# A change to a kernel

A Trainium2 kernel in Tile for eight cores. Each change is traced through the code before it is run; then its result is given, and at the end why.

## The inputs

From the reference program:

~~~python
kernel_name = 'mk_conv_preact_d2_conv_nchw512_13c884'
~~~

The reference program's inputs, by name, type and shape, before any split over the cores:

~~~text
x: bfloat16 [8, 512, 32, 32]
L0_conv_cv1_w: bfloat16 [512, 512, 1, 1]
L0_conv_cv1_bn: bfloat16 [4, 512]
L0_conv_cv2_w: bfloat16 [512, 1024, 1, 1]
L0_conv_cv2_bn: bfloat16 [4, 512]
L0_conv_m_cv1_w: bfloat16 [2, 256, 256, 3, 3]
L0_conv_m_cv1_bn: bfloat16 [2, 4, 256]
L0_conv_m_qkv_w: bfloat16 [2, 768, 256, 1, 1]
L0_conv_m_rw: bfloat16 [2, 1, 4, 64, 1, 32]
L0_conv_m_rh: bfloat16 [2, 1, 4, 64, 32, 1]
L0_conv_m_cv2_w: bfloat16 [2, 256, 256, 1, 1]
L0_conv_m_cv2_bn: bfloat16 [2, 4, 256]
L1_conv_conv_w: bfloat16 [512, 32, 3, 3]
L1_conv_bn1_gamma: bfloat16 [512]
L1_conv_bn1_beta: bfloat16 [512]
L1_conv_bn2_gamma: bfloat16 [512]
L1_conv_bn2_beta: bfloat16 [512]
L1_conv_prelu_a: bfloat16 [512]
~~~

## The kernel

This version passes the check below.

~~~python
from concourse import mybir
from concourse.libnrt import PhysicalAddress
from concourse.replica_groups import get_dma_mask_from_physical, logical_to_physical_core_id
import concourse.bass as bass
dt = mybir.dt
AF = mybir.ActivationFunctionType
ALU = mybir.AluOpType
AX = mybir.AxisListType
ET = mybir.EngineType
F32, F16, BF, I32 = dt.float32, dt.float16, dt.bfloat16, dt.int32
GROUPS = [list(range(8))]
def input_shard_spec():
    return {"x": (("core_a", "core_b", "hbm"), None, None, None)}
def kernel(tc, ins, outs):
    nc = tc.nc
    V, S, G, T, SY = nc.vector, nc.scalar, nc.gpsimd, nc.tensor, nc.sync
    out = outs[0]
    x_in = ins["x"]
    from contextlib import ExitStack
    with ExitStack() as es:
        pool = es.enter_context(tc.sbuf_pool(name="sb", bufs=1))
        work = es.enter_context(tc.sbuf_pool(name="wk", bufs=2))
        pph = ExitStack()
        pp = pph.enter_context(tc.psum_pool(name="ps", bufs=2))
        phase = ExitStack()
        ppool = phase.enter_context(tc.sbuf_pool(name="ph", bufs=1))
        def sb(shape, d, name):
            return pool.tile(shape, d, name=name)
        def pb(shape, d, name):
            return ppool.tile(shape, d, name=name)
        def mm(shape=(128, 512), d=F32, name="mm"):
            return pp.tile(list(shape), d, name=name, tag="mm")
        def big(name="big"):
            return pp.tile([128, 2, 512], F32, name=name, tag="S")
        manual = ExitStack()
        manual.enter_context(tc.manual_schedule(engines={ET.Pool}))
        xb = [sb([128, 1024], BF, f"xb{c}") for c in range(4)]
        xv = x_in[:, :, :, :].rearrange("o (c p) h w -> c p (o h w)", p=128)
        for c in range(4):
            (SY if c % 2 == 0 else S).dma_start(out=xb[c][:], in_=xv[c])
        cv1n = pb([128, 4, 512], BF, "cv1n")
        idb = sb([128, 128], BF, "idb")
        idh = sb([128, 128], F16, "idh")
        G.memset(idb[:], 0.0)
        G.affine_select(out=idb[:], in_=idb[:], pattern=[[-1, 128]], compare_op=ALU.not_equal, fill=1.0, base=0, channel_multiplier=1)
        g16 = sb([128, 128], F32, "g16")
        G.memset(g16[:], 1.0 / 16)
        G.affine_select(out=g16[:], in_=g16[:], pattern=[[-16, 8], [0, 16]], compare_op=ALU.is_ge, fill=0.0, base=0, channel_multiplier=1)
        G.affine_select(out=g16[:], in_=g16[:], pattern=[[16, 8], [0, 16]], compare_op=ALU.is_ge, fill=0.0, base=15, channel_multiplier=-1)
        ones = sb([128, 1], F32, "ones")
        G.memset(ones[:], 1.0)
        pw = sb([128, 16], F32, "pw")
        G.memset(pw[:], -0.5)
        ph5 = sb([128, 16], F32, "ph5")
        G.memset(ph5[:], 0.5)
        pm = sb([128, 2], F32, "pm")
        G.memset(pm[:, 0:1], -0.5)
        G.memset(pm[:, 1:2], -1.0)
        prm = sb([21, 512], BF, "prm")
        mcn = [pb([128, 2, 256 * 9], BF, f"mcn{i}") for i in range(2)]
        qkn = [pb([128, 6, 256], BF, f"qkn{i}") for i in range(2)]
        m2n = [pb([128, 2, 256], BF, f"m2n{i}") for i in range(2)]
        rwn = [pb([128, 2, 32], BF, f"rwn{i}") for i in range(2)]
        rhn = [pb([128, 2, 32], BF, f"rhn{i}") for i in range(2)]
        cv2n = pb([128, 4, 1024], BF, "cv2n")
        l1n = sb([128, 4, 288], BF, "l1n")
        SY.dma_start(out=cv1n[:], in_=ins["L0_conv_cv1_w"][:, :, :, :].rearrange("(b p) c h w -> p b (c h w)", p=128))
        G.dma_start(out=prm[0:4, :], in_=ins["L0_conv_cv1_bn"][:, :])
        G.dma_start(out=prm[4:8, :], in_=ins["L0_conv_cv2_bn"][:, :])
        G.dma_start(out=prm[8:16, 0:256], in_=ins["L0_conv_m_cv1_bn"][:, :, :].rearrange("i r c -> (i r) c"))
        G.dma_start(out=prm[8:16, 256:512], in_=ins["L0_conv_m_cv2_bn"][:, :, :].rearrange("i r c -> (i r) c"))
        for k, nm in enumerate(["bn1_gamma", "bn1_beta", "bn2_gamma", "bn2_beta", "prelu_a"]):
            G.dma_start(out=prm[16 + k:17 + k, :], in_=ins["L1_conv_" + nm][:].rearrange("(o c) -> o c", o=1))
        mv_ = ins["L0_conv_m_cv1_w"][:, :, :, :, :].rearrange("i (b p) c h w -> i b p (c h w)", p=128)
        for i in range(2):
            for b in range(2):
                (S if i == 0 and b == 1 else SY).dma_start(out=mcn[i][:, b, :], in_=mv_[i, b])
            SY.dma_start(out=qkn[i][:], in_=ins["L0_conv_m_qkv_w"][i].rearrange("(b p) c h w -> p b (c h w)", p=128))
            SY.dma_start(out=rwn[i][:], in_=ins["L0_conv_m_rw"][i].rearrange("o (b e) d h w -> (e d) b (o h w)", b=2))
            SY.dma_start(out=rhn[i][:], in_=ins["L0_conv_m_rh"][i].rearrange("o (b e) d h w -> (e d) b (o h w)", b=2))
            SY.dma_start(out=m2n[i][:], in_=ins["L0_conv_m_cv2_w"][i].rearrange("(b p) c h w -> p b (c h w)", p=128))
        SY.dma_start(out=cv2n[:], in_=ins["L0_conv_cv2_w"][:, :, :, :].rearrange("(b p) c h w -> p b (c h w)", p=128))
        SY.dma_start(out=l1n[:], in_=ins["L1_conv_conv_w"][:, :, :, :].rearrange("(b p) c h w -> p b (c h w)", p=128))
        V.tensor_copy(idh[:], idb[:])
        def rsqrt(dst, v, n):
            G.tensor_tensor(dst, v, pw[:, 0:n], ALU.pow)
        def chan_stats(dst, src_halves, name):
            st = work.tile([128, 2, 6], F32, name=name + "st", tag=name + "st")
            for k, s_ in enumerate(src_halves):
                V.bn_stats(st[:, k, :], s_)
            V.bn_aggr(dst, st[:].rearrange("p a b -> p (a b)"))
        cnt = [0]
        def evac(dst, src, eng=None):
            if eng == "act":
                S.copy(dst, src)
            else:
                V.tensor_copy(dst, src)
        def transposes(dst, srcs, ident=None, d=BF, eng=None):
            n = len(srcs)
            p = mm((128, 8, 128), d, name="tp")
            for k, s_ in enumerate(srcs):
                T.transpose(p[:, k, :], s_, (ident or idb)[:])
            evac(dst, p[:, 0:n, :].rearrange("p a b -> p (a b)"), eng)
        cv1T = pb([128, 4, 512], BF, "cv1T")
        def prep_cv1(half, eng):
            p = mm((128, 8, 128), BF, name="tp")
            for kb in range(4):
                for q in range(2):
                    T.transpose(p[:, kb * 2 + q, :], cv1n[:, half * 2 + q, kb * 128:(kb + 1) * 128], idb[:])
            evac(cv1T[:, :, half * 256:(half + 1) * 256], p[:].rearrange("p (a b) c -> p a (b c)", a=4), eng)
        def silu(dst, ps, blk, st, add=None, uact=False, x=False):
            sc, bi = SC[:, blk, st:st + 1], BI[:, blk, st:st + 1]
            shp = [128] + list(ps.shape[1:])
            t = work.tile(shp, F32, name="slt", tag="slt", bufs=2)
            u = work.tile(shp, F32, name="slu", tag="slu", bufs=2)
            S.activation(t[:], ps, AF.Tanh, scale=sc, bias=bi)
            if uact:
                S.activation(u[:], ps, AF.Identity, scale=sc, bias=bi)
            else:
                V.tensor_scalar(u[:], ps, sc, bi, ALU.mult, ALU.add)
            if add is None:
                V.scalar_tensor_tensor(dst, t[:], 1.0, u[:], ALU.add, ALU.mult)
            else:
                w = work.tile(shp, F16, name="slw", tag="slw", bufs=2)
                V.scalar_tensor_tensor(w[:], t[:], 1.0, u[:], ALU.add, ALU.mult)
                V.tensor_tensor(dst, w[:], add, ALU.add)
        mcT = [pb([128, 18, 256], BF, f"mcT{i}") for i in range(2)]
        qkT = [pb([128, 2, 768], BF, f"qkT{i}") for i in range(2)]
        m2T = [pb([128, 2, 256], BF, f"m2T{i}") for i in range(2)]
        rr = [pb([128, 2, 32, 32], F16, f"rr{i}") for i in range(2)]
        def conv_parts(i, engs):
            nat = mcn[i][:].rearrange("p b (c t) -> p b c t", t=9)
            fs = []
            for n, q0 in enumerate(range(0, 18, 4)):
                qs = range(q0, min(18, q0 + 4))
                def f(qs=qs, n=n):
                    transposes(mcT[i][:, qs[0]:qs[-1] + 1, :].rearrange("p a b -> p (a b)"),
                               [nat[:, mb, (q // 9) * 128:(q // 9 + 1) * 128, q % 9] for q in qs for mb in range(2)], eng=engs[n % len(engs)])
                fs.append((0.55, f))
            return fs
        def rest_parts(i, eng=None):
            def fq(kb):
                transposes(qkT[i][:, kb, :], [qkn[i][:, mb, kb * 128:(kb + 1) * 128] for mb in range(6)], eng=eng)
            def fm():
                transposes(m2T[i][:].rearrange("p a b -> p (a b)"), [m2n[i][:, mb, kb * 128:(kb + 1) * 128] for kb in range(2) for mb in range(2)], eng=eng)
            return [(0.4, lambda: fq(0)), (0.4, lambda: fq(1)), (0.3, fm)]
        def rr_sum(i, e=None):
            for b in range(2):
                (e or G).tensor_tensor(rr[i][:, b], rwn[i][:, b, :].rearrange("p (o w) -> p o w", o=1).to_broadcast([128, 32, 32]),
                                rhn[i][:, b, :].rearrange("p (h o) -> p h o", o=1).to_broadcast([128, 32, 32]), ALU.add)
        mv = sb([128, 4, 3], F32, "mv")
        rsum = sb([128, 2], F32, "rsum")
        junk = work.tile([128, 1024], BF, name="junk", tag="pt", bufs=3)
        S.activation(junk[:], xb[3][:], AF.Square, accum_out=rsum[:, 1:2])
        junk = work.tile([128, 1024], BF, name="junk", tag="pt", bufs=3)
        S.activation(junk[:], xb[3][:], AF.Copy, accum_out=rsum[:, 0:1])
        for c in range(3):
            chan_stats(mv[:, c, 0:2], [xb[c][:, 0:512], xb[c][:, 512:1024]], "gs")
        V.tensor_scalar(mv[:, 3, 0:2], rsum[:], 1.0 / 1024, None, ALU.mult)
        sqm = sb([128, 3, 1], F32, "sqm")
        V.tensor_tensor(sqm[:], mv[:, 0:3, 0:1], mv[:, 0:3, 0:1], ALU.mult)
        V.tensor_tensor(mv[:, 0:3, 1:2], mv[:, 0:3, 1:2], sqm[:], ALU.add)
        gp = mm((128, 4, 3), name="gp")
        T.matmul(gp[:, :, 0:2], lhsT=g16[:], rhs=mv[:, :, 0:2], start=True, stop=True)
        gm = sb([128, 4, 2], F32, "gm")
        V.tensor_copy(gm[:], gp[:, :, 0:2])
        gv = sb([128, 4], F32, "gv")
        V.tensor_tensor(gv[:], gm[:, :, 0], gm[:, :, 0], ALU.mult)
        V.tensor_tensor(gv[:], gm[:, :, 1], gv[:], ALU.subtract)
        V.tensor_scalar(gv[:], gv[:], 0.0, 1e-5, ALU.max, ALU.add)
        gr = sb([128, 4], F32, "gr")
        rsqrt(gr[:], gv[:], 4)
        gb = sb([128, 4], F32, "gb")
        V.scalar_tensor_tensor(gb[:], gm[:, :, 0], -1.0, gr[:], ALU.mult, ALU.mult)
        hx = pb([128, 4, 1024], F16, "hx")
        for hf in range(2):
            for c in range(4):
                sl = slice(hf * 512, (hf + 1) * 512)
                if c == 3:
                    S.activation(hx[:, c, sl], xb[c][:, sl], AF.Identity, scale=gr[:, c:c + 1], bias=gb[:, c:c + 1])
                else:
                    V.tensor_scalar(hx[:, c, sl], xb[c][:, sl], gr[:, c:c + 1], gb[:, c:c + 1], ALU.mult, ALU.add)
        prep_cv1(1, "act")
        ppt = mm((128, 4, 32), BF, name="ppt")
        for b in range(4):
            T.transpose(ppt[:, b, 0:21], prm[:, b * 128:(b + 1) * 128], idb[0:21, 0:21])
        PT = sb([128, 4, 21], F32, "PT")
        V.tensor_copy(PT[:], ppt[:, :, 0:21])
        bnv = PT[:, :, 0:16].rearrange("p b (s r) -> p b s r", r=4)
        vv = sb([128, 4, 4], F32, "vv")
        V.tensor_scalar(vv[:], bnv[:, :, :, 3], 1e-3, None, ALU.add)
        SC = sb([128, 4, 4], F32, "SC")
        G.tensor_tensor(SC[:, :, 0], vv[:, :, 0], pw[:, 0:4], ALU.pow)
        G.tensor_tensor(SC[:, :, 1:4], vv[:, :, 1:4], pw[:, 0:12].rearrange("p (a b) -> p a b", a=4), ALU.pow)
        BI = sb([128, 4, 4], F32, "BI")
        V.scalar_tensor_tensor(SC[:], SC[:], 0.5, bnv[:, :, :, 0], ALU.mult, ALU.mult)
        V.tensor_tensor(vv[:], bnv[:, :, :, 2], SC[:], ALU.mult)
        V.scalar_tensor_tensor(BI[:], bnv[:, :, :, 1], 0.5, vv[:], ALU.mult, ALU.subtract)
        c0 = conv_parts(0, ["act", None])
        r0 = rest_parts(0, "act")
        for _, f in c0:
            f()
        y0 = sb([128, 2, 2, 512], F16, "y0")
        yp = [sb([128, 2, 34, 34], F16, f"yp{k}") for k in range(2)]
        y3 = sb([128, 2, 2, 512], F16, "y3")
        for k in range(2):
            G.memset(yp[k][:, :, 0, :], 0.0)
            G.memset(yp[k][:, :, 33, :], 0.0)
            G.memset(yp[k][:, :, 1:33, 0:1], 0.0)
            G.memset(yp[k][:, :, 1:33, 33:34], 0.0)
        def win(t, b, r0, n, dy=1, dx=1):
            return t[:, b, r0 + dy:r0 + dy + n, dx:dx + 32]
        def rows(t, b, hf, dy=1, dx=1):
            return win(t, b, hf * 16, 16, dy, dx)
        def r32(ap):
            return ap.rearrange("p (r w) -> p r w", w=32)
        def cv1(mb, hf, ps):
            for kb in range(4):
                T.matmul(ps, lhsT=cv1T[:, kb, mb * 128:(mb + 1) * 128], rhs=hx[:, kb, hf * 512:(hf + 1) * 512], start=kb == 0, stop=kb == 3)
            if mb < 2:
                silu(y0[:, mb, hf, :], ps, mb, 0)
            else:
                silu(rows(yp[0], mb - 2, hf), r32(ps), mb, 0)
        for mb in (2, 3):
            ps = big("c1")
            for hf in range(2):
                cv1(mb, hf, ps[:, hf, :])
        z = pb([128, 2, 1024], F16, "z")
        qt = pb([128, 2, 1024], F16, "qt")
        kt = pb([128, 2, 1024], F16, "kt")
        vt = pb([128, 8, 4, 65], F16, "vt")
        G.memset(vt[:, :, :, 64:65], 1.0)
        on = pb([128, 8, 256], F16, "on")
        oT = pb([128, 2, 1024], F16, "oT")
        den = sb([128, 2, 32], F32, "den")
        def conv_group(i, mb, ps, r0, n):
            k = 0
            for kb in range(2):
                for tp in range(9):
                    T.matmul(ps, lhsT=mcT[i][:, kb * 9 + tp, mb * 128:(mb + 1) * 128],
                             rhs=win(yp[i], kb, r0, n, tp // 3, tp % 3), start=k == 0, stop=k == 17)
                    k += 1
            silu(z[:, mb, r0 * 32:(r0 + n) * 32], ps, mb, 2 + i)
        def q_half(i, b, hf):
            ps = mm(name="q")
            for kb in range(2):
                T.matmul(ps[:], lhsT=qkT[i][:, kb, b * 128:(b + 1) * 128], rhs=z[:, kb, hf * 512:(hf + 1) * 512], start=kb == 0, stop=kb == 1)
            S.copy(qt[:, b, hf * 512:(hf + 1) * 512], ps[:])
        def k_half(i, b, hf):
            ps = mm(name="k")
            for kb in range(2):
                T.matmul(ps[:], lhsT=qkT[i][:, kb, 256 + b * 128:256 + (b + 1) * 128], rhs=z[:, kb, hf * 512:(hf + 1) * 512], start=kb == 0, stop=kb == 1)
            V.tensor_tensor(kt[:, b, hf * 512:(hf + 1) * 512], ps[:], rr[i][:, b, hf * 16:(hf + 1) * 16, :].rearrange("p a b -> p (a b)"), ALU.add)
        def v_pair(i, jp):
            ps = mm((128, 2, 256), name="vps")
            for e in range(2):
                jb = jp * 2 + e
                for kb in range(2):
                    T.matmul(ps[:, e, :], lhsT=z[:, kb, jb * 128:(jb + 1) * 128], rhs=qkT[i][:, kb, 512:768], start=kb == 0, stop=kb == 1)
            V.tensor_copy(vt[:, jp * 2:jp * 2 + 2, :, 0:64], ps[:].rearrange("p e (h d) -> p e h d", h=4))
        def conv_top(i):
            for mb in range(2):
                ps = big("cva")
                conv_group(i, mb, ps[:, 0, 0:480], 0, 15)
        def conv_rest(i):
            ps = [big("cvb") for mb in range(2)]
            for mb in range(2):
                conv_group(i, mb, ps[mb][:, 0, 0:256], 15, 8)
            conv_group(i, 0, ps[0][:, 1, 0:288], 23, 9)
            for b in range(2):
                k_half(i, b, 0)
                q_half(i, b, 0)
            conv_group(i, 1, ps[1][:, 1, 0:288], 23, 9)
            v_pair(i, 0)
            v_pair(i, 1)
        fillers = []
        credit = [0.0]
        def fill(amount):
            credit[0] += amount
            while fillers and credit[0] >= 0:
                c_, f = fillers.pop(0)
                credit[0] -= c_
                f()
            if not fillers:
                credit[0] = min(credit[0], 0.0)
        def normalize(i, ih, b, o):
            for e in range(2):
                h = b * 2 + e
                oc = work.tile([128, 4, 65], F32, name="oc", tag="oc", bufs=2)
                V.tensor_copy(oc[:], o[e][:])
                dsl = den[:, i, ih * 16 + h * 4:ih * 16 + h * 4 + 4]
                G.tensor_copy(dsl, oc[:, :, 64])
                rc = work.tile([128, 4], F32, name="rc", tag="rc")
                V.reciprocal(rc[:], oc[:, :, 64])
                V.tensor_tensor(on[:, ih * 4:ih * 4 + 4, h * 64:(h + 1) * 64], oc[:, :, 0:64],
                                rc[:].rearrange("p (a o) -> p a o", o=1).to_broadcast([128, 4, 64]), ALU.mult)
        def back(i, ih, c):
            p = mm((128, 4, 128), F16, name="otp")
            for k in range(4):
                T.transpose(p[:, k, :], on[:, ih * 4 + k, c * 128:(c + 1) * 128], idh[:])
            V.tensor_copy(oT[:, c, ih * 512:(ih + 1) * 512], p[:].rearrange("p a b -> p (a b)"))
        def m2(i, ih, mb):
            ps = mm(name="m2")
            for kb in range(2):
                T.matmul(ps[:], lhsT=m2T[i][:, kb, mb * 128:(mb + 1) * 128], rhs=oT[:, kb, ih * 512:(ih + 1) * 512], start=kb == 0, stop=kb == 1)
            dst = rows(yp[1], mb, ih) if i == 0 else r32(y3[:, mb, ih, :])
            silu(dst, r32(ps[:]), 2 + mb, 2 + i, add=rows(yp[i], mb, ih))
        def attention(i, hooks):
            steps = [(ih, b, jb) for ih in range(2) for b in range(2) for jb in range(8)]
            pend = []
            o = {}
            for t in range(len(steps) + 1):
                if t < len(steps):
                    ih, b, jb = steps[t]
                    s_ = big("s")
                    for e in range(2):
                        T.matmul(s_[:, e, :], lhsT=kt[e * 64:(e + 1) * 64, b, jb * 128:(jb + 1) * 128],
                                 rhs=qt[e * 64:(e + 1) * 64, b, ih * 512:(ih + 1) * 512], start=True, stop=True)
                    p = work.tile([128, 2, 512], BF, name="pt", tag="pt", bufs=3)
                    S.activation(p[:], s_[:], AF.Exp, scale=0.125)
                    pend.append(p)
                for f in hooks.get(t, []):
                    f()
                if t:
                    ih, b, jb = steps[t - 1]
                    p = pend.pop(0)
                    if jb == 0:
                        o = [pp.tile([128, 4, 65], F32, name=f"o{e}", tag="o") for e in range(2)]
                    for e in range(2):
                        for ib in range(4):
                            T.matmul(o[e][:, ib, :], lhsT=p[:, e, ib * 128:(ib + 1) * 128], rhs=vt[:, jb, b * 2 + e, :],
                                     start=jb == 0 and ib == 0, stop=jb == 7 and ib == 3, skip_group_check=True)
                    if jb == 7:
                        normalize(i, ih, b, o)
                if t < len(steps):
                    fill(0.37)
        def exact(i, ih, b):
            for e in range(2):
                h = b * 2 + e
                for ib in range(ih * 4, ih * 4 + 4):
                    s_ = big("s")
                    for jh in range(2):
                        T.matmul(s_[:, jh, :], lhsT=qt[e * 64:(e + 1) * 64, b, ib * 128:(ib + 1) * 128],
                                 rhs=kt[e * 64:(e + 1) * 64, b, jh * 512:(jh + 1) * 512], start=True, stop=True)
                    mx = work.tile([128, 2], F32, name="mx", tag="mx")
                    V.tensor_reduce(mx[:, 0:1], s_[:].rearrange("p a b -> p (a b)"), axis=AX.X, op=ALU.max)
                    V.tensor_scalar(mx[:, 1:2], mx[:, 0:1], -0.125, None, ALU.mult)
                    p = work.tile([128, 8, 128], F16, name="pe", tag="pe", bufs=1)
                    sm = work.tile([128, 2], F32, name="sm", tag="sm")
                    S.activation(p[:].rearrange("p a b -> p (a b)"), s_[:].rearrange("p a b -> p (a b)"), AF.Exp, scale=0.125, bias=mx[:, 1:2], accum_out=sm[:, 0:1])
                    V.reciprocal(sm[:, 1:2], sm[:, 0:1])
                    tp = mm((128, 8, 128), F16, name="ptp")
                    for jb in range(8):
                        T.transpose(tp[:, jb, :], p[:, jb, :], idh[:])
                    pT = work.tile([128, 8, 128], F16, name="peT", tag="peT", bufs=1)
                    V.tensor_copy(pT[:], tp[:])
                    o = pp.tile([128, 65], F32, name="oe", tag="o")
                    for jb in range(8):
                        T.matmul(o[:], lhsT=pT[:, jb, :], rhs=vt[:, jb, h, :], start=jb == 0, stop=jb == 7)
                    V.tensor_scalar(on[:, ib, h * 64:(h + 1) * 64], o[:, 0:64], sm[:, 1:2], None, ALU.mult)
        def slow_block(i):
            conv_top(i)
            conv_rest(i)
            for b in range(2):
                k_half(i, b, 1)
                q_half(i, b, 1)
            v_pair(i, 2)
            v_pair(i, 3)
            for ih in range(2):
                for b in range(2):
                    exact(i, ih, b)
                for c in range(2):
                    back(i, ih, c)
                for mb in range(2):
                    m2(i, ih, mb)
        sw = sb([128, 4, 1], F32, "sw")
        eps2 = sb([128, 4, 1], F32, "eps2")
        wm = sb([128, 4, 2], F32, "wm")
        wab = sb([128, 4, 1], F32, "wab")
        bdT = [sb([128, 9, 128], BF, f"bdT{cb}") for cb in range(4)]
        bds = [pb([128, 9, 128], BF, f"bd{cb}") for cb in range(2)]
        def l1_stats(cb):
            st = work.tile([128, 6], F32, name="wst", tag="wst")
            V.bn_stats(st[:], l1n[:, cb, :])
            V.bn_aggr(wm[:, cb, :], st[:])
            wc = work.tile([128, 288], F32, name="wc", tag="wc", bufs=1)
            V.tensor_scalar(wc[:], l1n[:, cb, :], wm[:, cb, 0:1], None, ALU.subtract)
            V.tensor_reduce(wab[:, cb, :], wc[:], axis=AX.X, op=ALU.add, apply_absolute_value=True)
            bd = bds[cb % 2]
            if cb < 2:
                G.memset(bd[:], 0.0)
            w3 = l1n[:, cb, :].rearrange("p (c t) -> p t c", t=9)
            lt = work.tile([128, 9, 32], F32, name="lt", tag="lt", bufs=1)
            V.tensor_scalar(lt[:], w3, 0.0, None, ALU.is_lt)
            for g in range(4):
                gs = slice(g * 32, (g + 1) * 32)
                V.scalar_tensor_tensor(bd[gs, :, gs], w3[gs], 0.0, lt[gs], ALU.is_gt, ALU.subtract)
        def l1_t(cb, t0, t1):
            transposes(bdT[cb][:, t0:t1, :].rearrange("p a b -> p (a b)"), [bds[cb % 2][:, t, :] for t in range(t0, t1)])
        def l1_fin():
            V.tensor_scalar(wm[:, :, 1:2], wm[:, :, 1:2], 288.0 / 287.0, None, ALU.mult)
            V.tensor_tensor(sw[:], wab[:], wab[:], ALU.mult)
            V.reciprocal(sw[:], sw[:])
            V.scalar_tensor_tensor(eps2[:], sw[:], 1e-5 * 288.0 * 288.0, wm[:, :, 1:2], ALU.mult, ALU.mult)
        l1_parts = []
        for cb in range(4):
            l1_parts += [(0.0, lambda cb=cb: l1_stats(cb)), (0.35, lambda cb=cb: l1_t(cb, 0, 5)), (0.3, lambda cb=cb: l1_t(cb, 5, 9))]
        l1_parts.append((0.0, l1_fin))
        cv2s = cv2n[:].bitcast(F16)
        cv2T = sb([128, 8, 512], F16, "cv2T")
        BIh = sb([128, 4], F16, "BIh")
        def cv2_scale(mb):
            if mb == 0:
                V.tensor_copy(BIh[:], BI[:, :, 1])
            V.tensor_scalar(cv2s[:, mb, :], cv2n[:, mb, :], SC[:, mb, 1:2], None, ALU.mult)
        def cv2_t(kb):
            transposes(cv2T[:, kb:kb + 2, :].rearrange("p a b -> p (a b)"),
                       [cv2s[:, mb, (kb + q) * 128:(kb + q + 1) * 128] for q in range(2) for mb in range(4)], idh, F16)
        def yin(kb, hf):
            if kb < 2:
                return y0[:, kb, hf, :]
            if kb < 6:
                return rows(yp[kb // 2 - 1], kb % 2, hf)
            return y3[:, kb - 6, hf, :]
        c2p = sb([128, 1, 1024], F16, "c2p")
        def cv2_part(c, hf):
            ps = mm(name="c2p")
            for kb in range(6):
                T.matmul(ps[:], lhsT=cv2T[:, kb, c * 128:(c + 1) * 128], rhs=yin(kb, hf), start=kb == 0, stop=kb == 5)
            V.tensor_scalar(c2p[:, c, hf * 512:(hf + 1) * 512], ps[:], BI[:, c, 1:2], None, ALU.add)
        def cv1_y0(mb, hf):
            ps = mm(name="c1b")
            cv1(mb, hf, ps[:])
        sg = [sb([128, 34, 34], BF, f"sgn{c}") for c in range(4)]
        conv_top(0)
        for _, f in r0:
            f()
        rr_sum(0, V)
        conv_rest(0)
        fillers += [(0.0, lambda: prep_cv1(0, None))] + [(1.05, lambda mb=mb, hf=hf: cv1_y0(mb, hf)) for mb in range(2) for hf in range(2)]
        fillers += conv_parts(1, [None])
        fillers += rest_parts(1) + [(0, lambda: rr_sum(1))] + [(0.0, lambda mb=mb: cv2_scale(mb)) for mb in range(4)] + [(0.55, lambda kb=kb: cv2_t(kb)) for kb in range(0, 8, 2)] + l1_parts
        def hooks(i):
            return {
                0: [lambda: k_half(i, 0, 1)],
                1: [lambda: v_pair(i, 2)],
                2: [lambda: v_pair(i, 3)],
                4: [lambda: k_half(i, 1, 1)],
                10: [lambda: q_half(i, 0, 1)],
                12: [lambda: q_half(i, 1, 1)],
                18: [lambda: back(i, 0, 0)],
                19: [lambda: back(i, 0, 1)],
                21: [lambda: m2(i, 0, 0)],
                22: [lambda: m2(i, 0, 1)],
            }
        attention(0, hooks(0))
        for c in range(4):
            G.memset(sg[c][:, 0, :], 0.0)
            G.memset(sg[c][:, 33, :], 0.0)
            G.memset(sg[c][:, 1:33, 0:1], 0.0)
            G.memset(sg[c][:, 1:33, 33:34], 0.0)
        back(0, 1, 0)
        conv_ps = big("cva")
        conv_group(1, 0, conv_ps[:, 0, 0:480], 0, 15)
        back(0, 1, 1)
        m2(0, 1, 0)
        m2(0, 1, 1)
        conv_group(1, 1, conv_ps[:, 1, 0:480], 0, 15)
        conv_rest(1)
        fillers += [(1.6, lambda c=c, hf=hf: cv2_part(c, hf)) for c in range(1) for hf in range(2)]
        attention(1, hooks(1))
        for c in range(2):
            back(1, 1, c)
        for mb in range(2):
            m2(1, 1, mb)
        while fillers:
            fillers.pop(0)[1]()
        ok = sb([128, 2, 32], F32, "ok")
        ok2 = sb([128, 2, 32], F32, "ok2")
        oks = sb([128, 1], F32, "oks")
        V.tensor_scalar(ok[:], den[:], 1e-24, None, ALU.is_ge)
        V.tensor_scalar(ok2[:], den[:], 1e30, None, ALU.is_le)
        V.tensor_tensor(ok[:], ok[:], ok2[:], ALU.mult)
        V.tensor_reduce(oks[:], ok[:].rearrange("p a b -> p (a b)"), axis=AX.X, op=ALU.add)
        okp = mm((1, 1), name="okp")
        T.matmul(okp[:], lhsT=oks[:], rhs=ones[:], start=True, stop=True)
        fl = sb([1, 1], I32, "fl")
        V.tensor_scalar(fl[:], okp[:], -1.0, float(128 * 64), ALU.mult, ALU.add)
        manual.close()
        rv = nc.values_load(fl[0:1, 0:1], min_val=0, max_val=128 * 64)
        with tc.If(rv != 0):
            slow_block(0)
            slow_block(1)
            for hf in range(2):
                cv2_part(0, hf)
        phase.close()
        pph.close()
        tp_ = es.enter_context(tc.psum_pool(name="pt", bufs=3))
        def tbig(name):
            return tp_.tile([128, 2, 512], F32, name=name, tag="T")
        tpool = es.enter_context(tc.sbuf_pool(name="tl", bufs=1))
        def tb(shape, d, name):
            return tpool.tile(shape, d, name=name)
        x2 = [tb([128, 1024], F32, f"x2_{c}") for c in range(4)]
        h0 = [tb([128, 1024], F16, f"h0_{c}") for c in range(4)]
        xq = [tb([128, 1024], F16, f"xq_{c}") for c in range(4)]
        yo = [tb([128, 1024], BF, f"yo_{c}") for c in range(4)]
        s1 = [sb([128, 2], F32, f"s1_{c}") for c in range(4)]
        a1 = [sb([128, 8, 2], F32, f"a1_{c}") for c in range(4)]
        s2 = [sb([128, 2], F32, f"s2_{c}") for c in range(4)]
        a2 = [sb([128, 8, 2], F32, f"a2_{c}") for c in range(4)]
        rs = [tb([128, 8, 1024], BF, f"rs_{c}") for c in range(4)]
        KK = [sb([128, 32], F32, f"kk{c}") for c in range(4)]
        KB = [sb([128, 32], F32, f"kb{c}") for c in range(4)]
        psb = [None] * 4
        ov = out[:, :, :, :].rearrange("r (c p) h w -> c p r (h w)", p=128)
        eng = {ET.PE, ET.Activation, ET.DVE, ET.Pool}
        with tc.collective(replica_groups=GROUPS, shared_outs=[t[:] for t in a1 + a2 + rs], sems=12) as cc, tc.manual_schedule(engines=eng):
            st1 = [work.tile([128, 2, 6], F32, name="xst", tag="xst", bufs=4) for c in range(4)]
            st2 = [work.tile([128, 2, 6], F32, name="bst", tag="bst", bufs=4) for c in range(4)]
            psa = [None] * 4
            ta = {}
            def A_pe(c):
                ps = psa[c] = tbig("c2")
                for hf in range(2):
                    ks = (6, 7) if c == 0 else range(8)
                    T.matmul(ps[:, hf, :], lhsT=idh[:], rhs=c2p[:, 0, hf * 512:(hf + 1) * 512] if c == 0 else BIh[:, c:c + 1].to_broadcast([128, 512]), start=True, stop=False)
                    for kb in ks:
                        T.matmul(ps[:, hf, :], lhsT=cv2T[:, kb, c * 128:(c + 1) * 128], rhs=yin(kb, hf), start=False, stop=kb == 7)
            def A_act(c):
                for hf in range(2):
                    t = ta[c, hf] = tpool.tile([128, 512], F32, name="ta", tag="ta", bufs=4)
                    S.activation(t[:], psa[c][:, hf, :], AF.Tanh)
            def xs(c, hf):
                return x2[c][:, hf * 512:(hf + 1) * 512]
            def A_stt(c, hf):
                V.scalar_tensor_tensor(xs(c, hf), ta[c, hf][:], 1.0, psa[c][:, hf, :], ALU.add, ALU.mult)
            def A_add(c, hf, e):
                e.tensor_tensor(xs(c, hf), xs(c, hf), xb[c][:, hf * 512:(hf + 1) * 512], ALU.add)
            def A_bn(c, hf):
                V.bn_stats(st1[c][:, hf, :], xs(c, hf))
            def A_s1(c):
                k = KK[c]
                V.bn_aggr(k[:, 0:2], st1[c][:].rearrange("p a b -> p (a b)"))
                V.scalar_tensor_tensor(k[:, 20:21], k[:, 0:1], k[:, 0:1], k[:, 1:2], ALU.mult, ALU.add)
                V.tensor_scalar(k[:, 21:22], k[:, 0:1], -1.0, None, ALU.mult)
                V.tensor_copy(k[:, 22:23], k[:, 0:1])
                gp = tp_.tile([128, 3], F32, name="gp2", tag="g", bufs=2)
                T.matmul(gp[:], lhsT=g16[:], rhs=k[:, 20:23], start=True, stop=True)
                return gp
            def A_s2(c, gp):
                k = KK[c]
                V.tensor_copy(k[:, 4:7], gp[:])
                V.scalar_tensor_tensor(k[:, 7:8], k[:, 6:7], k[:, 5:6], k[:, 4:5], ALU.mult, ALU.add)
                V.tensor_scalar(k[:, 10:11], k[:, 7:8], 0.0, 1e-5, ALU.max, ALU.add)
                G.tensor_tensor(k[:, 12:13], k[:, 10:11], pw[:, 0:1], ALU.pow)
                V.tensor_tensor(k[:, 14:15], k[:, 0:1], k[:, 5:6], ALU.add)
                V.reciprocal(k[:, 13:14], k[:, 10:11])
                V.scalar_tensor_tensor(k[:, 15:16], k[:, 14:15], k[:, 14:15], k[:, 1:2], ALU.mult, ALU.add)
                V.tensor_tensor(s1[c][:, 1:2], k[:, 15:16], k[:, 13:14], ALU.mult)
            def A_s3(c):
                k = KK[c]
                V.tensor_tensor(s1[c][:, 0:1], k[:, 14:15], k[:, 12:13], ALU.mult)
                cc.remote_dma_broadcast_einops(a1[c][:], s1[c][:], remote_sem=cc.sems[c], repeat="R p f -> S p R f")
                V.tensor_tensor(k[:, 16:17], k[:, 5:6], k[:, 12:13], ALU.mult)
                V.tensor_tensor(k[:, 17:18], PT[:, c, 16:17], k[:, 12:13], ALU.mult)
                V.tensor_scalar(k[:, 19:20], k[:, 12:13], 1.0, None, ALU.add)
                V.tensor_tensor(k[:, 18:19], PT[:, c, 16:17], k[:, 16:17], ALU.mult)
            def B_h(c):
                k = KK[c]
                S.activation(h0[c][:], x2[c][:], AF.Identity, scale=k[:, 12:13], bias=k[:, 16:17])
            def B_q(c):
                k = KK[c]
                S.activation(xq[c][:], x2[c][:], AF.Identity, scale=k[:, 19:20], bias=k[:, 16:17])
            def B_s1(c):
                k, q = KK[c], KB[c]
                cc.wait_inc(cc.sems[c], 16, acquire=[a1[c][:]])
                V.tensor_reduce(q[:, 0:2], a1[c][:].rearrange("p r f -> p f r"), axis=AX.X, op=ALU.add)
                V.scalar_tensor_tensor(q[:, 2:3], q[:, 0:1], -1.0 / 64, q[:, 0:1], ALU.mult, ALU.mult)
                V.tensor_scalar(q[:, 3:4], q[:, 1:2], 0.125, 1e-5, ALU.mult, ALU.add)
                V.tensor_tensor(q[:, 4:5], q[:, 3:4], q[:, 2:3], ALU.add)
                V.tensor_scalar(q[:, 4:5], q[:, 4:5], 1e-5, None, ALU.max)
                G.tensor_tensor(q[:, 5:6], q[:, 4:5], ph5[:, 0:1], ALU.pow)
                V.scalar_tensor_tensor(q[:, 6:7], q[:, 0:1], -0.125, PT[:, c, 16:17], ALU.mult, ALU.mult)
                V.tensor_tensor(q[:, 6:7], q[:, 6:7], k[:, 18:19], ALU.add)
            def B_s2(c):
                k, q = KK[c], KB[c]
                V.scalar_tensor_tensor(q[:, 7:8], q[:, 5:6], PT[:, c, 17:18], q[:, 6:7], ALU.mult, ALU.add)
                S.activation(sg[c][:, 1:18, 1:33], r32(x2[c][:, 0:544]), AF.Sign, scale=k[:, 17:18], bias=q[:, 7:8])
                S.activation(sg[c][:, 18:33, 1:33], r32(x2[c][:, 544:1024]), AF.Sign, scale=k[:, 17:18], bias=q[:, 7:8])
            def B_pe(c):
                ps = psb[c] = tbig("bc")
                for hf in range(2):
                    for tp in range(9):
                        T.matmul(ps[:, hf, :], lhsT=bdT[c][:, tp, :], rhs=sg[c][:, hf * 16 + tp // 3:hf * 16 + tp // 3 + 16, tp % 3:tp % 3 + 32], start=tp == 0, stop=tp == 8)
            def B_bn(c, hf):
                V.bn_stats(st2[c][:, hf, :], psb[c][:, hf, :])
            def B_s3(c):
                q = KB[c]
                V.bn_aggr(q[:, 8:10], st2[c][:].rearrange("p a b -> p (a b)"))
                V.tensor_copy(s2[c][:, 0:1], q[:, 8:9])
                V.scalar_tensor_tensor(s2[c][:, 1:2], q[:, 8:9], q[:, 8:9], q[:, 9:10], ALU.mult, ALU.add)
                cc.remote_dma_broadcast_einops(a2[c][:], s2[c][:], remote_sem=cc.sems[4 + c], repeat="R p f -> S p R f")
                V.tensor_scalar(q[:, 17:18], PT[:, c, 20:21], -1.0, None, ALU.add)
            def C_s1(c):
                q = KB[c]
                cc.wait_inc(cc.sems[4 + c], 16, acquire=[a2[c][:]])
                V.tensor_reduce(q[:, 10:12], a2[c][:].rearrange("p r f -> p f r"), axis=AX.X, op=ALU.add)
                V.scalar_tensor_tensor(q[:, 12:13], q[:, 10:11], -1.0 / 64, q[:, 10:11], ALU.mult, ALU.mult)
                V.tensor_scalar(q[:, 16:17], q[:, 10:11], -0.125, None, ALU.mult)
                V.scalar_tensor_tensor(q[:, 13:14], q[:, 11:12], 0.125, q[:, 12:13], ALU.mult, ALU.add)
                V.tensor_scalar(q[:, 14:15], q[:, 13:14], 0.0, eps2[:, c, :], ALU.max, ALU.add)
                G.tensor_tensor(q[:, 15:16], q[:, 14:15], pw[:, 0:1], ALU.pow)
            def C_s2(c):
                q = KB[c]
                V.tensor_tensor(q[:, 18:19], q[:, 15:16], PT[:, c, 18:19], ALU.mult)
                V.scalar_tensor_tensor(q[:, 19:20], q[:, 18:19], q[:, 16:17], PT[:, c, 19:20], ALU.mult, ALU.add)
            ea = {}
            def C_act(c):
                q = KB[c]
                for hf in range(2):
                    e_ = ea[c, hf] = tpool.tile([128, 512], F16, name="e_", tag="e_", bufs=4)
                    S.activation(e_[:], psb[c][:, hf, :], AF.Identity, scale=q[:, 18:19], bias=q[:, 19:20])
            def C_el(c, hf):
                q = KB[c]
                sl = slice(hf * 512, (hf + 1) * 512)
                e_ = ea[c, hf]
                hh = tpool.tile([128, 512], F16, name="hh", tag="hh", bufs=2)
                g_ = tpool.tile([128, 512], F16, name="g_", tag="g_", bufs=2)
                V.tensor_tensor(hh[:], e_[:], h0[c][:, sl], ALU.add)
                V.tensor_tensor(g_[:], e_[:], xq[c][:, sl], ALU.add)
                V.tensor_scalar(hh[:], hh[:], 0.0, q[:, 17:18], ALU.min, ALU.mult)
                V.tensor_tensor(yo[c][:, sl], g_[:], hh[:], ALU.add)
            def C_send(c):
                for arm in tc.SwitchCoreId([ET.Pool], n=128):
                    rank = arm.logical % 8
                    ph = logical_to_physical_core_id(arm.logical - rank, 0, trn_type="TRN2")
                    pa = PhysicalAddress.from_phys(ph)
                    mask = get_dma_mask_from_physical(arm.pa.phys, ph)
                    cc.remote_dma(rs[c][:, rank, :], yo[c][:], remote_sem=cc.sems[8 + c], pid=pa.pnc, routing_id=pa.rid, dma_engine_mask=mask)
            A_pe(0)
            A_act(0)
            A_pe(1)
            A_act(1)
            A_stt(0, 0)
            A_add(0, 0, G)
            A_stt(0, 1)
            A_add(0, 1, V)
            A_bn(0, 1)
            A_bn(0, 0)
            gp = A_s1(0)
            A_pe(2)
            A_stt(1, 0)
            A_add(1, 0, G)
            A_s2(0, gp)
            A_stt(1, 1)
            A_s3(0)
            A_add(1, 1, V)
            B_h(0)
            B_s1(0)
            A_bn(1, 1)
            B_s2(0)
            A_act(2)
            B_pe(0)
            A_bn(1, 0)
            gp = A_s1(1)
            A_stt(2, 0)
            A_add(2, 0, G)
            A_s2(1, gp)
            A_stt(2, 1)
            A_s3(1)
            A_add(2, 1, G)
            B_q(0)
            A_bn(2, 0)
            B_s1(1)
            A_bn(2, 1)
            B_s2(1)
            A_pe(3)
            B_bn(0, 0)
            A_act(3)
            B_bn(0, 1)
            B_s3(0)
            B_pe(1)
            gp = A_s1(2)
            A_stt(3, 0)
            A_add(3, 0, G)
            C_s1(0)
            A_stt(3, 1)
            C_s2(0)
            C_act(0)
            A_s2(2, gp)
            C_el(0, 0)
            A_s3(2)
            C_el(0, 1)
            C_send(0)
            A_add(3, 1, G)
            B_h(1)
            B_q(1)
            B_s1(2)
            A_bn(3, 0)
            B_s2(2)
            B_bn(1, 0)
            B_bn(1, 1)
            B_s3(1)
            B_pe(2)
            A_bn(3, 1)
            gp = A_s1(3)
            C_s1(1)
            A_s2(3, gp)
            C_s2(1)
            C_act(1)
            A_s3(3)
            C_el(1, 0)
            C_el(1, 1)
            C_send(1)
            B_h(2)
            B_q(2)
            B_s1(3)
            B_s2(3)
            B_pe(3)
            B_bn(2, 0)
            B_bn(2, 1)
            B_s3(2)
            B_h(3)
            B_q(3)
            C_s1(2)
            C_s2(2)
            C_act(2)
            C_el(2, 0)
            C_el(2, 1)
            C_send(2)
            B_bn(3, 0)
            B_bn(3, 1)
            B_s3(3)
            C_s1(3)
            C_s2(3)
            C_act(3)
            C_el(3, 0)
            C_el(3, 1)
            C_send(3)
            for arm in tc.SwitchCoreId([ET.Pool, ET.SP], n=128):
                if arm.logical % 8 == 0:
                    ph = arm.pa.phys
                    n = 0
                    for r in range(8):
                        src = logical_to_physical_core_id(arm.logical + r, 0, trn_type="TRN2")
                        n += bin(get_dma_mask_from_physical(src, ph)).count("1")
                    for c in range(4):
                        cc.wait_inc(cc.sems[8 + c], n, acquire=[rs[c][:]])
                        SY.dma_start(out=ov[c], in_=rs[c][:])
~~~

## The check

Each version is built for the chip and then run in the instruction-level simulator with its race detector on. The run must end, and the outputs must be finite and agree with the reference within bounds. A version can fail by a data race, a semaphore race, a deadlock, NaN or inf, wrong values, a read of memory that it has not written, or a refusal by the build. The simulator fills memory that was never written with NaN and refuses most reads of bytes that still belong to an earlier tile. Tile gives a tile its slot at its first write; tiles of one tag take their slots in the order in which the code first writes them, while other ready work may be reordered; a deadlock over slots is found when the kernel is built.

## Change 1, to the kernel above

~~~diff
--- before.py
+++ after.py
@@ -33,7 +33,7 @@
         def big(name="big"):
             return pp.tile([128, 2, 512], F32, name=name, tag="S")
         manual = ExitStack()
-        manual.enter_context(tc.manual_schedule(engines={ET.Pool}))
+        manual.enter_context(tc.manual_schedule(engines={ET.PE, ET.Activation, ET.DVE, ET.Pool}))
         xb = [sb([128, 1024], BF, f"xb{c}") for c in range(4)]
         xv = x_in[:, :, :, :].rearrange("o (c p) h w -> c p (o h w)", p=128)
         for c in range(4):
@@ -148,6 +148,13 @@
             for b in range(2):
                 (e or G).tensor_tensor(rr[i][:, b], rwn[i][:, b, :].rearrange("p (o w) -> p o w", o=1).to_broadcast([128, 32, 32]),
                                 rhn[i][:, b, :].rearrange("p (h o) -> p h o", o=1).to_broadcast([128, 32, 32]), ALU.add)
+        y0 = sb([128, 2, 2, 512], F16, "y0")
+        yp = [sb([128, 2, 34, 34], F16, f"yp{k}") for k in range(2)]
+        for k in range(1):
+            G.memset(yp[k][:, :, 0, :], 0.0)
+            G.memset(yp[k][:, :, 33, :], 0.0)
+            G.memset(yp[k][:, :, 1:33, 0:1], 0.0)
+            G.memset(yp[k][:, :, 1:33, 33:34], 0.0)
         mv = sb([128, 4, 3], F32, "mv")
         rsum = sb([128, 2], F32, "rsum")
         junk = work.tile([128, 1024], BF, name="junk", tag="pt", bufs=3)
@@ -190,24 +197,19 @@
         vv = sb([128, 4, 4], F32, "vv")
         V.tensor_scalar(vv[:], bnv[:, :, :, 3], 1e-3, None, ALU.add)
         SC = sb([128, 4, 4], F32, "SC")
-        G.tensor_tensor(SC[:, :, 0], vv[:, :, 0], pw[:, 0:4], ALU.pow)
-        G.tensor_tensor(SC[:, :, 1:4], vv[:, :, 1:4], pw[:, 0:12].rearrange("p (a b) -> p a b", a=4), ALU.pow)
         BI = sb([128, 4, 4], F32, "BI")
-        V.scalar_tensor_tensor(SC[:], SC[:], 0.5, bnv[:, :, :, 0], ALU.mult, ALU.mult)
-        V.tensor_tensor(vv[:], bnv[:, :, :, 2], SC[:], ALU.mult)
-        V.scalar_tensor_tensor(BI[:], bnv[:, :, :, 1], 0.5, vv[:], ALU.mult, ALU.subtract)
+        def bn_pow(sl, n):
+            G.tensor_tensor(SC[:, :, sl], vv[:, :, sl], pw[:, 0:4 * n].rearrange("p (a b) -> p a b", a=4), ALU.pow)
+        def bn_cols(sl):
+            V.scalar_tensor_tensor(SC[:, :, sl], SC[:, :, sl], 0.5, bnv[:, :, sl, 0], ALU.mult, ALU.mult)
+            V.tensor_tensor(vv[:, :, sl], bnv[:, :, sl, 2], SC[:, :, sl], ALU.mult)
+            V.scalar_tensor_tensor(BI[:, :, sl], bnv[:, :, sl, 1], 0.5, vv[:, :, sl], ALU.mult, ALU.subtract)
+        bn_pow(slice(0, 1), 1)
+        bn_pow(slice(1, 4), 3)
+        bn_cols(slice(0, 1))
         c0 = conv_parts(0, ["act", None])
         r0 = rest_parts(0, "act")
-        for _, f in c0:
-            f()
-        y0 = sb([128, 2, 2, 512], F16, "y0")
-        yp = [sb([128, 2, 34, 34], F16, f"yp{k}") for k in range(2)]
         y3 = sb([128, 2, 2, 512], F16, "y3")
-        for k in range(2):
-            G.memset(yp[k][:, :, 0, :], 0.0)
-            G.memset(yp[k][:, :, 33, :], 0.0)
-            G.memset(yp[k][:, :, 1:33, 0:1], 0.0)
-            G.memset(yp[k][:, :, 1:33, 33:34], 0.0)
         def win(t, b, r0, n, dy=1, dx=1):
             return t[:, b, r0 + dy:r0 + dy + n, dx:dx + 32]
         def rows(t, b, hf, dy=1, dx=1):
@@ -221,15 +223,26 @@
                 silu(y0[:, mb, hf, :], ps, mb, 0)
             else:
                 silu(rows(yp[0], mb - 2, hf), r32(ps), mb, 0)
-        for mb in (2, 3):
-            ps = big("c1")
-            for hf in range(2):
-                cv1(mb, hf, ps[:, hf, :])
+        pc1 = [big("c1") for mb in range(2)]
+        cv1(2, 0, pc1[0][:, 0, :])
+        cv1(3, 0, pc1[1][:, 0, :])
+        bn_cols(slice(1, 4))
+        c0[0][1]()
+        cv1(2, 1, pc1[0][:, 1, :])
+        c0[1][1]()
+        cv1(3, 1, pc1[1][:, 1, :])
+        for _, f in c0[2:]:
+            f()
         z = pb([128, 2, 1024], F16, "z")
         qt = pb([128, 2, 1024], F16, "qt")
         kt = pb([128, 2, 1024], F16, "kt")
         vt = pb([128, 8, 4, 65], F16, "vt")
         G.memset(vt[:, :, :, 64:65], 1.0)
+        for k in range(1, 2):
+            G.memset(yp[k][:, :, 0, :], 0.0)
+            G.memset(yp[k][:, :, 33, :], 0.0)
+            G.memset(yp[k][:, :, 1:33, 0:1], 0.0)
+            G.memset(yp[k][:, :, 1:33, 33:34], 0.0)
         on = pb([128, 8, 256], F16, "on")
         oT = pb([128, 2, 1024], F16, "oT")
         den = sb([128, 2, 32], F32, "den")
@@ -319,7 +332,8 @@
                     p = work.tile([128, 2, 512], BF, name="pt", tag="pt", bufs=3)
                     S.activation(p[:], s_[:], AF.Exp, scale=0.125)
                     pend.append(p)
-                for f in hooks.get(t, []):
+                for c_, f in hooks.get(t, []):
+                    credit[0] -= c_
                     f()
                 if t:
                     ih, b, jb = steps[t - 1]
@@ -433,25 +447,25 @@
             cv1(mb, hf, ps[:])
         sg = [sb([128, 34, 34], BF, f"sgn{c}") for c in range(4)]
         conv_top(0)
+        rr_sum(0, V)
         for _, f in r0:
             f()
-        rr_sum(0, V)
         conv_rest(0)
         fillers += [(0.0, lambda: prep_cv1(0, None))] + [(1.05, lambda mb=mb, hf=hf: cv1_y0(mb, hf)) for mb in range(2) for hf in range(2)]
         fillers += conv_parts(1, [None])
         fillers += rest_parts(1) + [(0, lambda: rr_sum(1))] + [(0.0, lambda mb=mb: cv2_scale(mb)) for mb in range(4)] + [(0.55, lambda kb=kb: cv2_t(kb)) for kb in range(0, 8, 2)] + l1_parts
         def hooks(i):
             return {
-                0: [lambda: k_half(i, 0, 1)],
-                1: [lambda: v_pair(i, 2)],
-                2: [lambda: v_pair(i, 3)],
-                4: [lambda: k_half(i, 1, 1)],
-                10: [lambda: q_half(i, 0, 1)],
-                12: [lambda: q_half(i, 1, 1)],
-                18: [lambda: back(i, 0, 0)],
-                19: [lambda: back(i, 0, 1)],
-                21: [lambda: m2(i, 0, 0)],
-                22: [lambda: m2(i, 0, 1)],
+                0: [(0.53, lambda: k_half(i, 0, 1))],
+                1: [(1.05, lambda: v_pair(i, 2))],
+                2: [(1.05, lambda: v_pair(i, 3))],
+                4: [(0.53, lambda: k_half(i, 1, 1))],
+                10: [(0.53, lambda: q_half(i, 0, 1))],
+                12: [(0.53, lambda: q_half(i, 1, 1))],
+                18: [(0.26, lambda: back(i, 0, 0))],
+                19: [(0.26, lambda: back(i, 0, 1))],
+                21: [(0.53, lambda: m2(i, 0, 0))],
+                22: [(0.53, lambda: m2(i, 0, 1))],
             }
         attention(0, hooks(0))
         for c in range(4):
~~~

### Trace

**1. Hunks in order.**
- The manual schedule widens from Pool to PE, Activation, DVE and Pool.
- `y0`, `yp` and the border memsets of `yp[0]` move ahead of the group statistics.
- The bn fold is split into `bn_pow` and `bn_cols` over column slices of `SC`, `vv` and `BI`. The `c0` loop is taken out of this place.
- cv1 now uses `pc1`, two tiles of tag `S`. `bn_cols(slice(1, 4))` and the `c0` transposes (tag `mm`) sit between its halves.
- The `yp[1]` borders are cleared after `vt`.
- `attention` unpacks `(c_, f)` and subtracts `c_` from `credit[0]`.
- `rr_sum(0, V)` goes before `r0`.
- `hooks` carries costs.

**2. Four engines in code order: can slots lock?** PSUM holds `mm` 2 banks, `S` 2 x 2 banks and `o` 2 banks, which is 8 banks. `pc1` takes both `S` slots. Between its first and last use only `mm` tiles are requested (`c0[0][1]()`, `c0[1][1]()`), one at a time and each evacuated at once. `conv_top(0)` asks for `S` after the last silu on `pc1`. In `attention` each `s_` is read by the Exp right after its two matmuls, and `pt` has 3 slots with at most 2 pending. The `o` pair is copied out in `normalize` before the next `jb == 0`. No holder is needed by later code, so no slot cycle appears.

**3. bn slices.** For `slice(0, 1)` the operands are `SC[:, :, 0:1]`, `vv[:, :, 0:1]` and `pw[:, 0:4]` viewed as [128,4,1]. For `slice(1, 4)` they are [128,4,3], with `pw[:, 0:12]`. `bnv[:, :, sl, 0]` has the same shape. Could `bn_cols(0:1)` on Vector disturb the pow of columns 1 to 3 on GpSimd? It writes columns 0 of `vv` and `SC`, while the pow reads and writes columns 1..3, so the bytes are disjoint. The cv1 silus read only `SC[:, blk, 0:1]` and `BI[:, blk, 0:1]`, both written by the first `bn_cols`. The first reader of column 2 is `conv_top(0)`, after `bn_cols(slice(1, 4))`. All operands are in SBUF, which is legal for GpSimd.

**4. pc1 banks.** `pc1[0][:, 0, :]`, `pc1[1][:, 0, :]`, `pc1[0][:, 1, :]` and `pc1[1][:, 1, :]` are four separate 2 KiB banks, each a chain kb 0..3 with start at kb 0. The Trainium skill's PSUM page ties the clearing to one bank, so no chain clears another. `cv1T` columns 256..511 come from `prep_cv1(1, "act")`. The `c0` pieces 0, 1 and `c0[2:]` cover all five, so `mcT[0]` is complete before `conv_top(0)`.

**5. Moved memsets.** The `yp[0]` borders are written before the cv1 interior, and the `yp[1]` borders before any `m2(0, ...)`. Nothing in between reads them. `rr_sum(0, V)` reads `rwn[0]` and `rhn[0]` from DMAs and precedes `k_half(0, ...)`. These close.

**6. Hook shapes.** Every list now holds pairs, and `for c_, f in hooks.get(t, [])` unpacks them. `credit` exists at that time.

**7. Do the fillers still finish before their results are needed?** The first consumers after `attention(0)` are `conv_group(1, 0, ...)`, then `conv_group(1, 1, ...)` and `conv_rest(1)`. No `while fillers` stands between them; the only drain follows `attention(1)`. So `mcT[1]`, `qkT[1]` and `rr[1]` depend wholly on the credit.

Income: `fill(0.37)` runs for t = 0..31, 32 times, giving 11.84. Hook charges: 0.53 + 1.05 + 1.05 + 0.53 + 0.53 + 0.53 + 0.26 + 0.26 + 0.53 + 0.53 = 5.80. The net is 6.04.

**8. Running the loop.** A filler is popped when the cost already spent is at most the net credit so far.
- t=0: credit -0.53 + 0.37 = -0.16, nothing popped.
- t=1: -1.21 + 0.37 = -0.84.
- t=2: -1.89 + 0.37 = -1.52.
- t=4: -1.15 - 0.53 + 0.37 = -1.31.
- t=8: net 3.33 - 3.16 = 0.17. `prep_cv1(0, None)` (cost 0) and the first `cv1_y0` (1.05) pop.
- t=20: net 7.77 - 4.74 = 3.03, so the third `cv1_y0` (2.10 spent before it) has popped and the fourth (3.15 before it) has not.
- t=22: net 8.51 - 5.80 = 2.71.
- t=31: net 6.04, the largest of all t.

Spent-before values of the queue are: `cv1_y0` 0, 1.05, 2.10, 3.15; `conv_parts(1)` 4.20, 4.75, 5.30, 5.85, 6.40; then the rest parts from 6.95. With 6.04, the fourth conv part (5.85) is popped and the fifth (6.40) is not.

**9. What is missing.** `range(0, 18, 4)` makes the fifth part q = 16, 17, so `mcT[1][:, 16:18, :]` is unwritten when attention(0) ends. `conv_group(1, 0, conv_ps[:, 0, 0:480], 0, 15)` reads `mcT[i][:, kb * 9 + tp, ...]` up to 17 (kb=1, tp=7 and 8). Those weights have no writer earlier in the code. Before the change the net was 11.84, past the 6.95 and 8.05 points, so these parts were done in time.

The whole of `qkT[1]`, filled by `rest_parts(1)`, and `rr[1]` are also unwritten when `conv_rest(1)` calls `k_half(1, 0, 0)`, `q_half` and `v_pair`. Their writers run only as fillers inside `attention(1)`, after these reads in program order. Dependencies follow program order, so a later write cannot feed an earlier read.

**10. Could something rescue or rename this?** Reordering does not help, since the later transposes count as writes after the read. The memory could yield NaN in the accumulated conv; the check names a read of unwritten memory directly. `qkT[1]` has no first write, hence no slot, before its read, so the builder might stop there instead; the printed lines do not show how.

**11. Weighing.** Slots, banks, bn slices and memsets hold. The credit accounting starves the fillers on every schedule. The first consequence met is a matmul reading `mcT[1]` planes 16 and 17, and then `qkT[1]` and `rr[1]`, before anything writes them. The forecast is a refused read of never-written memory, with a builder stop or NaN as less likely names for the same fault.

Verdict before the run: it reads memory that it has not written, or goes out of bounds (chance of passing: 3 in 100).

### Result

The version read memory that it had not written, or went out of bounds.

~~~text
concourse.bass_interp.WorkerFailure: Worker process crashed during simulation: 1 (exit code 1), 2 (exit code 1), 3 (exit code 1), 4 (exit code 1), 5 (exit code 1), 6 (exit code 1), 7 (exit code 1), 8 (exit code 1)
Worker 1 raised RuntimeError: Attempt to read data for sbuf tensor mcT1_176 (id: 33) accessed memory that's uninitialized
(The other workers' errors are in this exception's `raised`, and on stderr.)
~~~

## Trying a fix

Steps 7 to 9 found it: `mcT1` in the message is `mcT[1]`, whose planes 16 and 17 miss their filler when net credit ends at 6.04. Income must also cover the 5.80 of hook charges and pass 8.05, where `rr_sum(1)` stands. Raising `fill` keeps the charges and interleaving.

~~~diff
--- before.py
+++ after.py
@@ -348,5 +348,5 @@
                         normalize(i, ih, b, o)
                 if t < len(steps):
-                    fill(0.37)
+                    fill(0.55)
         def exact(i, ih, b):
             for e in range(2):
~~~

Thirty-two fills give 17.60, less 5.80 of charges 11.80. The fifth conv part needs 6.40, the rest parts at most 7.75 and `rr_sum(1)` 8.05; all are passed by t=25. The same helpers run in the same queue order, each evacuating its `mm` tile. New risk is small: pops land at other steps, under code order on four engines. A fault past this crash, in the second attention or the tail, could still show. Chance of passing: 90 in 100.

The patched version passed the check.

The run confirms that the raised income issues all needed fillers before `conv_group(1, 0, ...)`, with the hook charges kept; the patched version was not run on a chip. It cures the fault. It gives up the old pace of 0.37 in both attention calls, and still rests on arithmetic: 11.80 against 8.05. A drain of the needed fillers right after `attention(0)` is another place to mend, and would hold whatever the costs.

## Why change 1 failed

Trace-time bookkeeping decides the case, and the rule comes from the code: `fill` pops a filler only while `credit[0] >= 0`, and nothing drains the list between `attention(0)` and its first consumers. In the first kernel uncharged hooks protected these lines: 6.40 is passed at t = 17 (6.66) and 8.05 at t = 21 (8.14).

A chip would be harmed: the code issues no earlier write of those weights, so the matmuls would use whatever bytes SBUF holds (not run).

The trace in hindsight. The forecast before the run of the change was right, and steps 7 to 9 decided it. Step 10 left open whether the builder might stop on `qkT[1]` or NaN appear first; the result settles both: the simulator ran and refused the read. The further unwritten reads of `qkT[1]` and `rr[1]` in `conv_rest(1)` follow from the same arithmetic, but the run stopped before showing them. The patched version does not have them, since its net credit of 8.50 at t = 25 passes 8.05, where `rr_sum(1)`, the last needed filler, stands.

To carry over. When a change charges costs against a credit that paces deferred work, add up income and charges by hand and check that every filler whose output is read after the loop has been issued by then, or that a drain stands before the first reader.
